# GNN message-passing kernel: three on-chip source selections per chunk instead of two, with the one-hot scratch buffers moved

A Trainium2 kernel in raw Bass, reviewed for correctness before it was run.

## The reference

~~~python
import numpy as np
import jax
import jax.numpy as jnp
def _softmax(x, axis=-1):
    return jax.nn.softmax(x, axis=axis)
def _gelu(x):
    return jax.nn.gelu(x, approximate=True)
def _silu(x):
    return jax.nn.silu(x)
def _sigmoid(x):
    return jax.nn.sigmoid(x)
def _layernorm(x, axis=-1, eps=1e-05):
    m = jnp.mean(x, axis=axis, keepdims=True)
    v = jnp.var(x, axis=axis, keepdims=True)
    return (x - m) / jnp.sqrt(v + eps)
def _scatter_add(tgt, idx, src, axis=0):
    return tgt.at[idx].add(src)
def _segment_sum(src, seg, n):
    return jax.ops.segment_sum(src, seg, n)
kernel_name = 'mk_gnn_preln_d1_gnn_r8_5e6148'
def setup_inputs(seed: int=0):
    np.random.seed(seed)
    _w = jnp.asarray
    def _rec_inputs():
        import jax
        import jax.numpy as jnp
        _gk = jax.random.key(seed)
        x = -0.0005121 + 1.001 * jax.random.normal(jax.random.fold_in(_gk, 1), (12500, 32), jnp.float32)
        src = jax.random.randint(jax.random.fold_in(_gk, 2), (400000,), 0, 12500, jnp.int32)
        dst = jax.random.randint(jax.random.fold_in(_gk, 3), (400000,), 0, 12500, jnp.int32)
        _o = jnp.argsort(dst, stable=True)
        src = src[_o]
        dst = dst[_o]
        edge_attr_16 = 0.00012405 + 0.99998 * jax.random.normal(jax.random.fold_in(_gk, 11), (400000, 16), jnp.float32)
        edge_type_8 = jax.random.randint(jax.random.fold_in(_gk, 13), (400000,), 0, 8, jnp.int32)
        node_type_4 = jax.random.randint(jax.random.fold_in(_gk, 14), (12500,), 0, 4, jnp.int32)
        return (x, src, dst, edge_attr_16, edge_type_8, node_type_4)
    x, src, dst, edge_attr_16, edge_type_8, node_type_4 = _rec_inputs()
    def _L0_gnn_setup():
        import jax, jax.numpy as jnp
        import numpy as np
        N = 12500
        E = 200000
        IN = 32
        OUT = 32
        NT = 4
        ET = 8
        ETE = 16
        ED = 16
        EAE = 16
        SLOPE = 0.2
        def _lrelu(v):
            return jnp.where(v >= 0, v, SLOPE * v)
        key = jax.random.key(seed)
        ks = jax.random.split(key, 10)
        x = jax.random.normal(ks[0], (N, IN), jnp.float32)
        edge_index = jax.random.randint(ks[1], (2, E), 0, N)
        node_type = jax.random.randint(ks[2], (N,), 0, NT)
        edge_type = jax.random.randint(ks[3], (E,), 0, ET)
        edge_attr = jax.random.normal(ks[4], (E, ED), jnp.float32)
        s = 1.0 / np.sqrt(IN)
        hetero_w = jax.random.uniform(ks[5], (NT, IN, OUT), jnp.float32, -s, s)
        hetero_b = jnp.zeros((NT, OUT), jnp.float32)
        edge_type_emb = jax.random.normal(ks[6], (ET, ETE), jnp.float32)
        edge_attr_w = jax.random.normal(ks[7], (ED, EAE), jnp.float32) / np.sqrt(ED)
        att_w = jax.random.normal(ks[8], (2 * OUT + ETE + EAE, 1), jnp.float32) * 0.1
        lin_w = jax.random.normal(ks[9], (OUT + EAE, OUT), jnp.float32) / np.sqrt(OUT + EAE)
        return dict(x=x, edge_attr=edge_attr, hetero_w=hetero_w, hetero_b=hetero_b, edge_type_emb=edge_type_emb, edge_attr_w=edge_attr_w, att_w=att_w, lin_w=lin_w, edge_index=edge_index, node_type=node_type, edge_type=edge_type)
    _L0_gnn_all = _L0_gnn_setup()
    _L0_gnn_in = {k: v for k, v in _L0_gnn_all.items() if k in ('hetero_w', 'hetero_b', 'edge_type_emb', 'edge_attr_w', 'att_w', 'lin_w')}
    del _L0_gnn_all
    return {'x': x, 'src': src, 'dst': dst, 'edge_attr_16': edge_attr_16, 'edge_type_8': edge_type_8, 'node_type_4': node_type_4, 'L0_gnn_hetero_w': _L0_gnn_in['hetero_w'], 'L0_gnn_hetero_b': _L0_gnn_in['hetero_b'], 'L0_gnn_edge_type_emb': _L0_gnn_in['edge_type_emb'], 'L0_gnn_edge_attr_w': _L0_gnn_in['edge_attr_w'], 'L0_gnn_att_w': _L0_gnn_in['att_w'], 'L0_gnn_lin_w': _L0_gnn_in['lin_w']}
def reference(x, src, dst, edge_attr_16, edge_type_8, node_type_4, L0_gnn_hetero_w, L0_gnn_hetero_b, L0_gnn_edge_type_emb, L0_gnn_edge_attr_w, L0_gnn_att_w, L0_gnn_lin_w):
    import jax
    import jax.numpy as jnp
    def _L0_gnn_ref(x, edge_attr, hetero_w, hetero_b, edge_type_emb, edge_attr_w, att_w, lin_w, edge_index, node_type, edge_type):
        import jax, jax.numpy as jnp
        import numpy as np
        N = 12500
        E = 200000
        IN = 32
        OUT = 32
        NT = 4
        ET = 8
        ETE = 16
        ED = 16
        EAE = 16
        SLOPE = 0.2
        def _lrelu(v):
            return jnp.where(v >= 0, v, SLOPE * v)
        xl = jnp.einsum('ni,nio->no', x, hetero_w[node_type]) + hetero_b[node_type]
        src, dst = (edge_index[0], edge_index[1])
        ete = _lrelu(edge_type_emb[edge_type])
        eae = _lrelu(edge_attr @ edge_attr_w)
        x_i = xl[dst]
        x_j = xl[src]
        alpha = _lrelu(jnp.concatenate([x_i, x_j, ete, eae], axis=-1) @ att_w)
        amax = jax.ops.segment_max(alpha, dst, num_segments=N)
        alpha = jnp.exp(alpha - amax[dst])
        denom = jax.ops.segment_sum(alpha, dst, num_segments=N)
        alpha = alpha / (denom[dst] + 1e-16)
        msg = jnp.concatenate([x_j, eae], axis=-1) @ lin_w * alpha
        out = jax.ops.segment_sum(msg, dst, num_segments=N)
        return out
    edge_index = jnp.stack([src, dst])
    h = jnp.maximum(_layernorm(x, axis=-1), 0.0)
    x = x + _L0_gnn_ref(h, edge_attr_16, L0_gnn_hetero_w, L0_gnn_hetero_b, L0_gnn_edge_type_emb, L0_gnn_edge_attr_w, L0_gnn_att_w, L0_gnn_lin_w, edge_index, node_type_4, edge_type_8)
    return x
_drawn_inputs = setup_inputs
def setup_inputs(seed=0):
    import zlib
    import numpy as np
    out = dict(_drawn_inputs(seed))
    spreads = {'L0_gnn_hetero_b': (0.0, 0.1)}
    factors = {'L0_gnn_edge_type_emb': 4.747}
    for name, (base, spread) in spreads.items():
        noise = np.random.default_rng([zlib.crc32(name.encode()), seed]).standard_normal(out[name].shape)
        drawn = base * np.exp(spread * noise) if base else spread * noise
        out[name] = jnp.asarray(drawn.astype(out[name].dtype))
    for name, factor in factors.items():
        out[name] = (out[name] * factor).astype(out[name].dtype)
    return out
~~~

## The kernel before

This version passed the check below.

Parts that the change does not touch are left out, as marked.

~~~python
import concourse.bass as bass
from concourse import mybir
from contextlib import ExitStack
N_NODES = 12500
N_EDGES = 400000
F_IN = 32
F_EDGE = 16
N_NODE_TYPES = 4
N_EDGE_TYPES = 8
SLOPE = 0.2
P = 128
EPP = N_EDGES // P
NPP = -(-N_NODES // P)
N_PAD = P * NPP
T = 25
CHUNKS = EPP // T
U = 5
ITERS = CHUNKS // U
TURN = T // 5
AHEAD = 2
BLOCK = 5
BPC = T // BLOCK
N_BLOCKS = N_EDGES // BLOCK
NO_ROWS = 10
DIGITS = (98, 4, 4, 8, 8)
DIGIT_AT = (0, 98, 102, 106, 114)
KD = sum(DIGITS)
LO = 128
PICK_T = 4
PICKS = -(-T // PICK_T)
SIGNS_AFTER = PICKS - 2
PART_AT = (0, 12, 24, T)
TS = (2, 2, 2, 2, 2)
TS_BEFORE = (0, 2, 4, 6, 8)
TS_ITER = sum(TS)
TSM = max(TS)
SEL = CHUNKS * TSM
G = 5
TG = T // G
YW = F_IN + 2
NG = 7
GN = NPP // NG
VW = F_IN + 1
RW = F_IN + 3
HALF = VW - F_IN // 2
META = 2 * T + 1
BIG = 3.0e38
OUT_OF = -float(2 ** 126)
ROUND = 12582912.0
N7 = 7
NODE_ITERS = NPP // N7
WARM_UP = 14
MB = N7 * N_NODE_TYPES
def gnn_kernel(nc, x, meta, dst_rows, dst_tmajor, type_tmajor, sel_src, row_edges, row_last, edge_attr_t, node_type,
               hetero_wT, hetero_bT, edge_type_emb, edge_attr_w, att_w, lin_w, out):
    fp32, bf16, i32 = mybir.dt.float32, mybir.dt.bfloat16, mybir.dt.int32
    ALU, ACT, AX = mybir.AluOpType, mybir.ActivationFunctionType, mybir.AxisListType
    ds = bass.ds
    table_dram = nc.dram_tensor("table_dram", (N_PAD, YW), fp32, kind="Internal").ap()
    digit_dram = nc.dram_tensor("digit_dram", (len(DIGITS), CHUNKS, T * P), bf16, kind="Internal").ap()
    score_dram = nc.dram_tensor("score_dram", (N_PAD,), fp32, kind="Internal").ap()
    sel_code_dram = nc.dram_tensor("sel_code_dram", (CHUNKS, TSM * P), mybir.dt.float16, kind="Internal").ap()
    rows_dram = nc.dram_tensor("rows_dram", (N_EDGES + N_PAD * BLOCK, RW), fp32, kind="Internal").ap()
    rows_pm = rows_dram[0:N_EDGES, :].rearrange("(p e) f -> p e f", p=P)
    rows_after = rows_dram[1:N_EDGES + 1, :].rearrange("(p e) f -> p e f", p=P)
    node_rows = rows_dram[N_EDGES:N_EDGES + N_PAD * BLOCK, :].rearrange("(p n) f -> p n f", p=P)
    row_blocks = rows_dram.rearrange("(b j) f -> b (j f)", j=BLOCK)
    ctx = ExitStack()
    with ctx:
        def sb(name, shape, dt=fp32):
            return ctx.enter_context(nc.sbuf_tensor(name, shape, dt))
        def sem(name):
            return ctx.enter_context(nc.semaphore(name))
        ident = sb("ident", [P, P])
        part = sb("part", [P, 1])
        free98 = sb("free98", [P, NPP])
        free128 = sb("free128", [P, P])
        half128 = sb("half128", [P, P])
        node_id = sb("node_id", [P, NPP])
        part_group = sb("part_group", [P, NG])
        group_row = sb("group_row", [MB, N7])
        group_sel = sb("group_sel", [MB, N7])
        types8 = sb("types8", [P, N_EDGE_TYPES])
        scores_w = sb("scores_w", [F_IN, YW])
        het_wT = sb("het_wT", [F_IN, P])
        het_bT = sb("het_bT", [F_IN, N_NODE_TYPES])
        node_w = sb("node_w", [P, YW])
        het_bT7 = sb("het_bT7", [F_IN, N7, N_NODE_TYPES])
        node_b = sb("node_b", [MB, YW])
        node_b7 = sb("node_b7", [MB, N7, YW])
        attr_w = sb("attr_w", [G * F_EDGE, G * F_EDGE])
        msg_w = sb("msg_w", [G * F_EDGE, G * VW])
        emb = sb("emb", [P, N_EDGE_TYPES, F_EDGE])
        emb_act = sb("emb_act", [P, N_EDGE_TYPES, F_EDGE])
        att_type = sb("att_type", [P, F_EDGE])
        type_score = sb("type_score", [P, N_EDGE_TYPES])
        parts = sb("parts", [P, 3, NG, VW * GN], bf16)
        x_sb = parts[:].rearrange("p k g m -> p (k g m)").bitcast(fp32)[:, 0:NPP * F_IN].rearrange(
            "p (n f) -> p n f", f=F_IN)
        h = sb("h", [P, NPP, F_IN])
        node_buf = sb("node_buf", [P, NPP * RW])
        table = node_buf[:, 0:NPP * YW].rearrange("p (n f) -> p n f", f=YW)
        def in_node_buf(at, shape, parts=P):
            size = shape[0] * shape[1]
            return node_buf[0:parts, at:at + size].rearrange("p (a b) -> p a b", b=shape[1])
        stat = sb("stat", [P, 4, NPP])
        ntype = sb("ntype", [P, NPP], i32)
        ntype_f = sb("ntype_f", [P, NPP])
        tmask = sb("tmask", [P, NPP, N_NODE_TYPES])
        hm = [sb(f"hm{k}", [P, N7, P]) for k in range(2)]
        hmask = [sb(f"hmask{k}", [P, MB]) for k in range(2)]
        hmT = [sb(f"hmT{k}", [P, N7 * P]) for k in range(2)]
        maskT = [sb(f"maskT{k}", [MB, P]) for k in range(2)]
        s_node = sb("s_node", [P, NPP])
        s_full = sb("s_full", [P, LO])
        s_dst = sb("s_dst", [P, LO])
        lo_digit = [sb(f"lo_digit{k}", [P, LO]) for k in range(3)]
        out_of = sb("out_of", [P, LO])
        row_base = sb("row_base", [P, 6])
        row_code = sb("row_code", [P, 1])
        digit_pen = sb("digit_pen", [P, 3])
        type_col = sb("type_col", [P, 1])
        type_row = sb("type_row", [P, N_EDGE_TYPES])
        dst_f = sb("dst_f", [P, EPP])
        hi_f = sb("hi_f", [P, EPP])
        dst_i = hi_f[:].bitcast(i32)
        meta_sb = [sb(f"meta{u}", [P, META], i32) for u in range(U)]
        attr_sb = [sb(f"attr{u}", [G * F_EDGE, TG * P]) for u in range(U)]
        hib_sb = [sb(f"hib{u}", [P, T * P], bf16) for u in range(U)]
        gath = [sb(f"gath{u}", [P, T, YW]) for u in range(U)]
        rows = [sb(f"rows{u}", [P, T, RW]) for u in range(U)]
        onehot = sb("onehot", [P, -(-EPP // 2)])
        onehot_last = sb("onehot_last", [P, (T - PART_AT[2]) * P])
        digit_i = node_buf[:, 0:EPP].bitcast(i32)
        digit_b = [onehot[:].bitcast(bf16)[:, 0:EPP], *(b[:, 0:EPP] for b in hib_sb[1:])]
        type_i = h[:].rearrange("p n f -> p (n f)")[:, 0:EPP].bitcast(i32)
        eae_s = in_node_buf(0, [2, TG * P // 2], G * F_EDGE)
        eae = in_node_buf(TG * P, [2, TG * P // 2], G * F_EDGE)
        dstc = [sb(f"dstc{u}", [P, T + 1]) for u in range(U)]
        hic = [sb(f"hic{u}", [P, BPC]) for u in range(U)]
        loc = [sb(f"loc{u}", [P, BPC]) for u in range(U)]
        sign_hi = hi_f[:, 0:BPC * P // 2].bitcast(bf16).rearrange("p (t m) -> p t m", m=P)
        sign_lo = hi_f[:, BPC * P // 2:BPC * (P + NPP) // 2].bitcast(bf16).rearrange("p (t m) -> p t m", m=NPP)
        pen = sb("pen", [P, T])
        dscore = sb("dscore", [P, T])
        alpha = sb("alpha", [P, T])
        mrun = sb("mrun", [P, T + 1])
        args = sb("args", [P, 2, T])
        wts = sb("wts", [P, 2, T])
        keep = sb("keep", [P, VW, T + 1])
        sums = sb("sums", [P, VW, T + 1])
        sel_code = sb("sel_code", [P, SEL], mybir.dt.float16)
        sel_node = sb("sel_node", [P, SEL])
        code_sb = [dst_f[:, (NG + u) * (TSM * P // 2):(NG + u + 1) * (TSM * P // 2)].bitcast(mybir.dt.float16)
                   for u in range(U)]
        sel_onehot = dst_f[:, 0:NG * TSM * P // 2].bitcast(bf16).rearrange("p (g e) -> p g e", g=NG)
        onehot_parts = [onehot[:, 0:PART_AT[1] * P], dst_f[:, NG * TSM * P // 2 + U * TSM * P // 2:][:, 0:PART_AT[1] * P], onehot_last[:]]
        sel_mask = sb("sel_mask", [P, TSM, GN])
        sel_prod = h[:].rearrange("p n f -> p (n f)")[:, T * NPP:T * NPP + VW * GN].rearrange("p (f n) -> p f n", n=GN)
        table_group = [table[:, g * GN:(g + 1) * GN, 0:VW].rearrange("p n f -> p f n") for g in range(NG)]
        part_rest = [b[:].rearrange("p a b -> p (a b)")[:, 0:VW * GN].rearrange("p (f n) -> p f n", n=GN)
                     for b in (*rows, *hm)]
        def part_of(k, g):
            return parts[:, k, g, :].rearrange("p (f n) -> p f n", n=GN)
        last_in_buf = [(buf.rearrange("p (n j f) -> p n j f", j=BLOCK, f=RW), n) for buf, n in (
            *((b[:].bitcast(fp32)[:, 0:9 * BLOCK * RW], 9) for b in hib_sb),
            (dst_f[:, 0:17 * BLOCK * RW], 17), (hi_f[:, 0:17 * BLOCK * RW], 17),
            (node_buf[:, 0:19 * BLOCK * RW], 19))][::-1]
        last_at = [sum(n for _, n in last_in_buf[0:k]) for k in range(len(last_in_buf) + 1)]
        is_node = hm[0][:].rearrange("p a b -> p (a b)")[:, 0:NPP * (BLOCK + 1)].rearrange("p (n j) -> p n j", j=BLOCK + 1)
        is_last = hm[1][:].rearrange("p a b -> p (a b)")[:, 0:NPP * BLOCK].rearrange("p (n j) -> p n j", j=BLOCK)
        no_rows = gath[0][:].rearrange("p a b -> p (a b)")[:, 0:NO_ROWS * RW].rearrange("p (n f) -> p n f", f=RW)
        sel_tmp = [h[:].rearrange("p n f -> p (n f)")[:, k * 2 * SEL:(k + 1) * 2 * SEL] for k in range(3)]
        differ = sb("differ", [P, P], bf16)
        sign_sums = sb("sign_sums", [P, NPP])
        sign_parts = sb("sign_parts", [P, 3, NPP], bf16)
        cnt = sb("cnt", [P, NPP])
        pos = sb("pos", [P, NPP], i32)
        redge_i = sb("redge_i", [P, 4], i32)
        redge = sb("redge", [P, 4])
        rlast_i = sb("rlast_i", [P, P], i32)
        rlast = sb("rlast", [P, P])
        head = sb("head", [P, 8])
        head_idx = sb("head_idx", [P, 2], i32)
        own = sb("own", [P, RW])
        tails = sb("tails", [P, RW])
        contrib = sb("contrib", [P, P])
        mtail = sb("mtail", [P, P])
        wtail = sb("wtail", [P, P])
        wtailT = sb("wtailT", [P, P])
        fix = sb("fix", [P, 4])
        joined = sb("joined", [P, RW])
        scale = sb("scale", [P, 2, NPP])
        falls = sb("falls", [P, 2])
        unsorted = sb("unsorted", [P, 1])
        unsorted_i = sb("unsorted_i", [P, 1], i32)
        before_me = sb("before_me", [P, P])
        tile_rows = sb("tile_rows", [P, RW])
        next_row = sb("next_row", [P, 2])
        mg = sb("mg", [P, 8])
        merge_idx = sb("merge_idx", [P, 2], i32)
        def bank(name, n=1):
            return ctx.enter_context(nc.psum_tensor(name, [P, n, 512], fp32))
        ps_attr = bank("ps_attr", 2)
        ps_msg = bank("ps_msg", 2)
        ps_pick = bank("ps_pick", 2)
        ps_misc = bank("ps_misc", 2)
        ps_sel = ps_misc[:, 0, 0:VW * GN]
        terms = ps_misc[:, 1, 0:HALF * (T + 1)].rearrange("p (f t) -> p f t", t=T + 1)
        halves = ((0, F_IN // 2), (F_IN // 2, VW))
        ps_signs = ps_pick[:, 1, 0:NPP]
        msg_parts = [(ps_msg[:, b, 0:n * VW].rearrange("p (t f) -> p t f", f=VW), slice(3 * G * b, 3 * G * b + n))
                     for b, n in enumerate((3 * G, 2 * G))]
        ps_hmT = [ps_attr, ps_pick]
        weights_in = sem("weights_in")
        zeroed = sem("zeroed")
        diag_in = sem("diag_in")
        x_in = sem("x_in")
        dst_in = sem("dst_in")
        consts = sem("consts")
# ... lines 221 to 317 left out
        def selected(i, u):
            return i * TS_ITER + TS_BEFORE[u]
        def start_at_one(eng, *sems):
            for s in sems:
# ... lines 322 to 327 left out
        def _(sp):
# ... lines 329 to 364 left out
            sp.dma_start(type_i, type_tmajor).then_inc(type_in, 16)
            sp.dma_start(dst_f[:].bitcast(i32), dst_rows).then_inc(dst_in, 16)
            sp.wait_ge(s_node_out, 16)
            sp.dma_start(s_full[0:DIGITS[0], :], score_dram.rearrange("(p n) -> p n", n=LO)).then_inc(s_full_in, 16)
# ... lines 369 to 414 left out
        def _(pool):
# ... lines 416 to 432 left out
            def gather_chunk(i, u, first):
                c = i * U + u - AHEAD
                phases = ((picked, count(c * PICKS + 2)), (picked, count(c * PICKS + 4)), (picked, count(c * PICKS + 7)),
                          (msg_added, count(c + 1)), (sums_ready, count(c + 1)))
                pool.wait_ge(meta_in[u], (i + 1) * 16)
                pool.sem_inc(gather_turns, 1)
                for k, (phase, reached) in enumerate(phases):
                    if not first:
                        pool.wait_ge(phase, reached)
                        pool.sem_inc(gather_turns, 1)
                    for t in range(k * TURN, min((k + 1) * TURN, T - TS[u])):
                        nc.gpsimd.indirect_dma_start(
                            gath[u][:, t, :], None, table_dram,
# ... lines 446 to 486 left out
        def _(act):
# ... lines 488 to 505 left out
            act.wait_ge(tab_sb, NODE_ITERS + 2)
            for g in range(NG):
                nc.scalar.copy(part_of(0, g), table_group[g]).then_inc(part_copied, 1)
            for g in range(NG):
                act.wait_ge(rest_ready, g + 1)
                nc.scalar.copy(part_of(1, g), part_rest[g]).then_inc(part_copied, 1)
            for g in range(NG):
                act.wait_ge(rest_ready, NG + g + 1)
                last = nc.scalar.copy(part_of(2, g), part_rest[g])
            last.then_inc(parts_ready, 1)
# ... lines 516 to 518 left out
            def scale_attr(c):
                act.wait_ge(attr_mm, c + 1)
                act.wait_ge(eae_ready, count(c))
                nc.scalar.mul(eae_s, ps_attr[0:G * F_EDGE, :, 0:TG * P // 2], SLOPE).then_inc(eae_scaled, 1)
            def chunk(i, u, final):
                c = i * U + u
                act.wait_ge(places_ready, c + 1)
# ... lines 526 to 539 left out
                nc.scalar.copy(keep[:, :, 1:T + 1], wts[:, 1:2, :].broadcast_to([P, VW, T])).then_inc(
                    keep_ready, 1)
                if not final:
                    scale_attr(c + 1)
                act.wait_ge(sums_ready, count(c + 1))
# ... lines 545 to 565 left out
        def _(pe):
# ... lines 567 to 576 left out
            def transposes(n, k):
                pe.wait_ge(hm_ready, n + 1)
                if not isinstance(n, int) or n:
                    pe.wait_ge(hmT_sb, n)
                    pe.wait_ge(maskT_sb, n)
# ... lines 582 to 599 left out
            for _ in range(WARM_UP):
                nc.tensor.matmul(ps_pick[:, 0, 0:512], zeros[:, 0:P], zeros[:, 0:512], start=True, stop=True)
            transposes(0, 0)
            with pe.Fori(0, NODE_ITERS // 2 - 1) as i:
                transposes(i * 2 + 1, 1)
                products(i * 2, 0)
                transposes(i * 2 + 2, 0)
                products(i * 2 + 1, 1)
            transposes(NODE_ITERS - 1, 1)
            products(NODE_ITERS - 2, 0)
            products(NODE_ITERS - 1, 1)
            pe.wait_ge(falls_ready, 1)
            nc.tensor.matmul(ps_misc[:, 0, 0:1], before_me[:], falls[:, 0:1], start=True, stop=True).then_inc(
                falls_mm, 1)
            pe.wait_ge(s_parts, 1)
            pe.wait_ge(diag_in, 3 * G * 16)
            def select(i, u, j):
                pe.wait_ge(sel_onehot_ready if j else sel_first_ready, i * U + u + 1)
                pe.wait_ge(sel_read, count(selected(i, u) + j))
                for g in range(NG):
                    for k in range(3):
                        last = nc.tensor.matmul(ps_sel, sel_onehot[:, g, j * P:(j + 1) * P],
                                                parts[:, k, g, :], start=(g == 0 and k == 0),
                                                stop=(g == NG - 1 and k == 2))
                last.then_inc(sel_mm, 1)
            def dst_scores(c, g):
                pe.wait_ge(onehot_ready, c + 1)
                pe.wait_ge(picked, count(c * PICKS + (g - 1 if g else 0)))
                if g == 1:
                    pe.wait_ge(signs_summed, count(c))
                for t in range(g * PICK_T, min(T, (g + 1) * PICK_T)):
                    j = t - g * PICK_T
                    k = t // PART_AT[1]
                    at = (t - PART_AT[k]) * P
                    last = nc.tensor.matmul(ps_pick[:, g % 2, j * LO:(j + 1) * LO],
                                            onehot_parts[k][0:KD, at:at + P], s_dst[0:KD, :],
                                            start=True, stop=True)
                last.then_inc(pick_mm, 1)
            def attr_product(i, u):
                pe.wait_ge(attr_in[u], (i + 1) * 16)
                for b in range(2):
                    last = nc.tensor.matmul(ps_attr[0:G * F_EDGE, b, 0:TG * P // 2], attr_w[:],
                                            attr_sb[u][:, b * (TG * P // 2):(b + 1) * (TG * P // 2)],
                                            start=True, stop=True)
                last.then_inc(attr_mm, 1)
            def chunk(i, u, final):
                c = i * U + u
                after = (i if u < U - 1 else i + 1, (u + 1) % U)
                dst_scores(c, 0)
                dst_scores(c, 1)
                if not final:
                    select(*after, 0)
                dst_scores(c, 2)
                dst_scores(c, 3)
                pe.wait_ge(eae_ready, count(c + 1))
                if not final:
                    attr_product(*after)
                pe.wait_ge(msg_used, count(2 * c))
                eae_flat = eae.rearrange("k a b -> k (a b)")
                for g in range(TG):
                    last = nc.tensor.matmul(ps_msg[:, g // 3, g % 3 * G * VW:(g % 3 + 1) * G * VW],
                                            eae_flat[:, g * P:(g + 1) * P], msg_w[:], start=True, stop=True)
                last.then_inc(msg_mm, 1)
                for g in range(4, PICKS):
                    dst_scores(c, g)
                pe.wait_ge(signs_ready, c + 1)
                pe.wait_ge(picked, count(c * PICKS + SIGNS_AFTER + 1))
                for t in range(BPC):
                    last = nc.tensor.matmul(ps_signs, sign_hi[:, t, :], sign_lo[:, t, :], start=(t == 0),
                                            stop=(t == BPC - 1))
                last.then_inc(signs_mm, 1)
                if not final:
                    select(*after, 1)
            attr_product(0, 0)
            pe.wait_ge(parts_ready, 1)
            for j in range(TS[0]):
                select(0, 0, j)
            with pe.Fori(0, ITERS - 1) as i:
                for u in range(U):
                    chunk(i, u, False)
            for u in range(U):
                chunk(ITERS - 1, u, u == U - 1)
            pe.wait_ge(sign_parts_ready, 1)
            for k in range(3):
                last = nc.tensor.matmul(ps_misc[:, 1, 0:NPP], differ[:], sign_parts[:, k, :], start=(k == 0),
                                        stop=(k == 2))
            last.then_inc(differ_mm, 1)
            flag = is_unsorted(pe)
            with pe.If(flag < 1):
                pe.wait_ge(tails_in, 16)
                pe.wait_ge(head_idx_ready, 1)
                nc.tensor.transpose(ps_misc[:, 0, 0:P], mtail[:], ident[:]).then_inc(mtail_mm, 1)
                pe.wait_ge(texp_done, 1)
                nc.tensor.transpose(ps_misc[:, 0, P:2 * P], wtail[:], ident[:]).then_inc(wtailT_mm, 1)
                pe.wait_ge(wtailT_sb, 1)
                nc.tensor.matmul(ps_misc[:, 0, 2 * P:2 * P + VW], wtailT[:], tails[:, 0:VW], start=True,
                                 stop=True).then_inc(tsum_mm, 1)
            with pe.If(flag >= 1):
                with pe.Fori(0, EPP) as t:
                    pe.wait_ge(merge_keys, t + 1)
                    nc.tensor.transpose(ps_misc[:, 0, 0:P], mtail[:], ident[:])
                    nc.tensor.transpose(ps_misc[:, 0, P:2 * P], contrib[:], ident[:]).then_inc(merge_keys_mm, 1)
                    pe.wait_ge(merge_exp, t + 1)
                    nc.tensor.transpose(ps_misc[:, 1, 0:P], wtail[:], ident[:]).then_inc(merge_wT_mm, 1)
                    pe.wait_ge(merge_wT_sb, t + 1)
                    nc.tensor.matmul(ps_misc[:, 1, 2 * P:2 * P + VW], wtailT[:], tile_rows[:, 0:VW], start=True,
                                     stop=True).then_inc(merge_sum_mm, 1)
        @block.vector
        def _(dve):
            v = nc.vector
            dve.sem_inc(tab_sb, 2)
            start_at_one(dve, maskT_sb, eae_ready, signs_summed, picked, msg_added, msg_used, sums_ready, sel_read)
            steps = [0]
            def done(ins, at=0):
                steps[0] += 1
                ins.then_inc(dve_step, 1)
                dve.wait_ge(dve_step, at + steps[0])
            def step(ins):
                steps[0] += 1
                ins.then_inc(dve_step, 1)
                return steps[0]
            def need(k, at):
                dve.wait_ge(dve_step, at + k)
            def stage(own_steps):
                taken = [0]
                def stage_done(ins, at=0):
                    taken[0] += 1
                    ins.then_inc(own_steps, 1)
                    dve.wait_ge(own_steps, at + taken[0])
                return stage_done
            def dst_first(u):
                return dstc[u][:, 1:T + 1].rearrange("p (a b) -> p a b", b=BLOCK)[:, :, 0]
            placed = [0]
            def place(n, i, u, at=0):
                if n == 0:
                    dve.wait_ge(meta_in[u], (i + 1) * 16)
# ... lines 736 to 813 left out
            v.tensor_copy(s_node[:], table[:, :, F_IN + 1]).then_inc(s_node_ready, 1)
            for g in range(NG):
                dve.wait_ge(part_copied, g + 1)
                v.tensor_tensor(part_rest[g], table_group[g], part_of(0, g), ALU.subtract).then_inc(rest_ready, 1)
            for g in range(NG):
                dve.wait_ge(part_copied, NG + g + 1)
                v.tensor_tensor(part_rest[g], part_rest[g], part_of(1, g), ALU.subtract).then_inc(rest_ready, 1)
            dve.wait_ge(dst_in, 32)
# ... lines 822 to 874 left out
            done(v.tensor_copy(rlast[:], rlast_i[:]))
            done(v.tensor_copy(hi_f[:], dst_f[:].bitcast(i32)))
            v.memset(before_me[:], 1.0)
            done(v.scalar_tensor_tensor(dst_f[:, 0:EPP - 1], hi_f[:, 0:EPP - 1], 1.0, hi_f[:, 1:EPP], ALU.mult,
                                        ALU.is_gt, accum_out=falls[:, 0:1]))
            done(v.tensor_tensor(falls[:, 1:2], redge[:, 2:3], redge[:, 0:1], ALU.is_gt))
# ... lines 881 to 883 left out
            v.tensor_copy(unsorted_i[:], unsorted[:]).then_inc(unsorted_ready, 1)
            v.tensor_scalar(dst_f[:], hi_f[:], redge[:, 0:1], 0.0, ALU.is_equal, ALU.add,
                            accum_out=head[:, 0:1]).then_inc(head_counted, 1)
            dve.wait_ge(head_counted, 1)
# ... lines 888 to 898 left out
            done(v.scalar_tensor_tensor(contrib[:], rlast[:], redge[:, 0:1], contrib[:], ALU.is_equal, ALU.mult))
            def select_onehots(u, tiles, ready):
                for g in range(NG):
                    last = v.tensor_scalar(sel_onehot[:, g, tiles], code_sb[u][:, tiles], part_group[:, g:g + 1],
                                           None, ALU.is_equal)
                last.then_inc(ready, 1)
            def select_first(i, u):
                c = i * U + u
                dve.wait_ge(code_in[u], (i + 1) * 16)
                if not isinstance(c, int) or c:
                    dve.wait_ge(sel_mm, count(selected(i, u) - TS[u - 1] + 1))
                select_onehots(u, slice(0, P), sel_first_ready)
            def select_others(i, u):
                c = i * U + u
                dve.wait_ge(sel_mm, count(selected(i, u)))
                select_onehots(u, slice(P, TS[u] * P), sel_onehot_ready)
                return step(v.tensor_tensor(sel_mask[:], sel_node[:, ds(c * TSM, TSM)].unsqueeze(2).broadcast_to(
                    [P, TSM, GN]), free98[:, 0:GN].unsqueeze(1).broadcast_to([P, TSM, GN]), ALU.is_equal))
            def take_product(i, u, j):
                dve.wait_ge(sel_mm, count(selected(i, u) + j + 1))
                v.tensor_tensor(sel_prod, ps_sel.rearrange("p (f n) -> p f n", n=GN),
                                sel_mask[:, j:j + 1, :].broadcast_to([P, VW, GN]), ALU.mult).then_inc(sel_read, 1)
            def take_sum(i, u, j):
                dve.wait_ge(sel_read, count(selected(i, u) + j + 1))
                return step(v.tensor_reduce(gath[u][:, T - 1 - j, 0:VW], sel_prod, AX.X, ALU.add))
            def picks(c, g):
                dve.wait_ge(pick_mm, count(c * PICKS + g + 1))
                tiles = slice(g * PICK_T, min(T, (g + 1) * PICK_T))
                n = tiles.stop - tiles.start
                v.tensor_reduce(dscore[:, tiles], ps_pick[:, g % 2, 0:n * LO].rearrange("p (t m) -> p t m", m=LO),
                                AX.X, ALU.max).then_inc(picked, 1)
            def sum_signs(c):
                dve.wait_ge(signs_mm, count(c + 1))
                dve.wait_ge(signs_summed, count(c))
                v.tensor_tensor(sign_sums[:], sign_sums[:], ps_signs, ALU.add).then_inc(signs_summed, 1)
            def dst_onehot(i, u):
                dve.wait_ge(hib_in[u], (i + 1) * 16 * len(DIGITS))
                for k, part_of_it in enumerate(onehot_parts):
                    tiles = slice(PART_AT[k] * P, PART_AT[k + 1] * P)
                    last = v.tensor_scalar(part_of_it[0:KD, :], hib_sb[u][0:KD, tiles], row_code[0:KD, :], None,
                                           ALU.is_equal)
                last.then_inc(onehot_ready, 1)
            def chunk(i, u, at, final):
                c = i * U + u
                after = (i if u < U - 1 else i + 1, (u + 1) % U)
                k_pen = step(v.tensor_tensor(pen[:], dstc[u][:, 1:T + 1], dstc[u][:, 0:T], ALU.is_equal))
                picks(c, 0)
                need(k_pen, at)
                step(v.tensor_scalar(pen[:], pen[:], BIG, BIG, ALU.mult, ALU.subtract))
                picks(c, 1)
                dve.wait_ge(eae_scaled, c + 1)
                dve.wait_ge(msg_mm, count(c))
                v.tensor_tensor(eae, eae_s, ps_attr[0:G * F_EDGE, :, 0:TG * P // 2], ALU.max).then_inc(
                    eae_ready, 1)
                if not final:
                    k_sel = select_others(*after)
                    need(k_sel, at)
                    take_product(*after, 0)
                picks(c, 2)
                if not final:
                    take_sum(*after, 0)
                    if not isinstance(i, int) or c + 2 < CHUNKS:
                        select_first(i if u < U - 2 else i + 1, (u + 2) % U)
                for g in range(3, PICKS):
                    picks(c, g)
                if not final:
                    dst_onehot(*after)
                dve.wait_ge(gathered[u], (i + 1) * (16 * (T - TS[u])))
                dve.wait_ge(msg_mm, count(c + 1))
                for part_of_it, tiles in msg_parts:
                    last = v.tensor_tensor(part_of_it, gath[u][:, tiles, 0:VW], part_of_it, ALU.add)
                last.then_inc(msg_added, 1)
                step(v.tensor_copy(mrun[:, 0:1], mrun[:, T:T + 1]))
                dve.wait_ge(msg_added, count(c + 1))
                dve.wait_ge(picked, count((c + 1) * PICKS))
                for part_of_it, tiles in msg_parts:
                    last = v.tensor_tensor(alpha[:, tiles], part_of_it[:, :, F_IN], dscore[:, tiles], ALU.add)
                k = step(last)
                need(k, at)
                k = step(v.scalar_tensor_tensor(alpha[:], alpha[:], SLOPE, alpha[:], ALU.mult, ALU.max))
                need(k, at)
                k = step(v.tensor_tensor_scan(mrun[:, 1:T + 1], pen[:], alpha[:], mrun[:, 0:1], ALU.add, ALU.max))
                if not final:
                    place(0, *after, at)
                need(k, at)
                k = step(v.tensor_tensor(args[:, 1, :], mrun[:, 0:T], pen[:], ALU.add))
                v.tensor_tensor(args[:, 0, :], alpha[:], mrun[:, 1:T + 1], ALU.subtract)
                need(k, at)
                v.tensor_tensor(args[:, 1, :], args[:, 1, :], mrun[:, 1:T + 1], ALU.subtract).then_inc(
                    args_ready, 1)
                if not final:
                    place(1, *after, at)
                sum_signs(c)
                dve.wait_ge(sums_ready, count(c))
                if not final:
                    place(2, *after, at)
                    place(3, *after, at)
                for n, (f0, f1) in enumerate(halves):
                    fn = min(f1, F_IN)
                    v.tensor_copy(terms[:, 0:f1 - f0, 0:1], sums[:, f0:f1, T:T + 1])
                    if n == 0:
                        dve.wait_ge(exp_done, c + 1)
                    else:
                        v.tensor_copy(terms[:, F_IN - f0, 1:T + 1], wts[:, 0, :])
                    for part_of_it, tiles in msg_parts:
                        last = v.tensor_tensor(
                            terms[:, 0:fn - f0, 1 + tiles.start:1 + tiles.stop].rearrange("p f t -> p t f"),
                            part_of_it[:, :, f0:fn], wts[:, 0, tiles].unsqueeze(2).broadcast_to(
                                [P, tiles.stop - tiles.start, fn - f0]), ALU.mult)
                    last.then_inc(msg_used, 1)
                    if n == 0:
                        dve.wait_ge(keep_ready, c + 1)
                        dve.wait_ge(rows_sums, count(c))
                    dve.wait_ge(msg_used, count(2 * c + n + 1))
                    last = v.tensor_tensor_scan(sums[:, f0:f1, :].rearrange("p f t -> p (f t)"),
                                                keep[:, f0:f1, :].rearrange("p f t -> p (f t)"),
                                                terms[:, 0:f1 - f0, :].rearrange("p f t -> p (f t)"), 0.0, ALU.mult, ALU.add)
                    if n == 0:
                        need(step(last), at)
                last.then_inc(sums_ready, 1)
                if not final:
                    take_product(*after, 1)
                    take_sum(*after, 1)
            dve.wait_ge(table_out, 16)
            select_first(0, 0)
            need(select_others(0, 0), 0)
            dst_onehot(0, 0)
            for j in range(TS[0]):
                take_product(0, 0, j)
                need(take_sum(0, 0, j), 0)
            select_first(0, 1)
            before = steps[0]
            STEPS = U * 12 + TS_ITER
# ... lines 1032 to 1075 left out
            with dve.If(flag >= 1):
# ... lines 1077 to 1079 left out
                STEPS = 14
# ... lines 1081 to 1140 left out
def kernel(x, src, dst, edge_attr_16, edge_type_8, node_type_4, L0_gnn_hetero_w, L0_gnn_hetero_b,
# ... lines 1142 to 1154 left out
    row_edges = np.stack([rows[:, 0], rows[:, -1], np.concatenate([none, rows[:-1, -1]]),
                          np.concatenate([rows[1:, 0], none])], axis=1)
    attr = np.asarray(edge_attr_16).reshape(P, CHUNKS, TG, G, F_EDGE).transpose(3, 4, 1, 2, 0)
    sel = src.reshape(P, CHUNKS, T)[:, :, :T - 1 - TSM:-1]
    arrays = {
        "x_in": np.concatenate([x, np.zeros((pad, F_IN), x.dtype)]).reshape(P, NPP, F_IN),
# ... lines 1161 to 1166 left out
        "row_last_in": rows[:, -1],
        "edge_attr_t_in": attr.reshape(G * F_EDGE, CHUNKS, TG * P),
        "node_type_in": np.concatenate([node_type, np.zeros((pad,), node_type.dtype)]).reshape(P, NPP),
        "hetero_wT_in": np.asarray(L0_gnn_hetero_w).transpose(2, 0, 1).reshape(F_IN, N_NODE_TYPES * F_IN),
# ... lines 1171 to 1178 left out
    for name in list(arrays):
        arrays[name] = np.ascontiguousarray(arrays[name])
        args.append(nc.dram_tensor(name, arrays[name].shape, mybir.dt.from_np(arrays[name].dtype),
                                   kind="ExternalInput").ap())
    out = nc.dram_tensor("out_dram", (P, NPP, F_IN), mybir.dt.float32, kind="ExternalOutput").ap()
# ... lines 1184 to 1187 left out
~~~

## The change

Each 25-tile chunk fetches most source rows by indirect DMA and produces the last `TS[u]` tiles on chip, by one-hot matmuls against the bf16-split table in `parts`. The change raises `TS` from 2 to 3, so each chunk issues one indirect gather fewer. The third selection is spread over the chunk: TensorE issues selections 0, 1 and 2 at three points, and VectorE takes the extra result between `picks`. The larger `sel_onehot` and `code_sb` fill more of `dst_f`, so the second and third destination one-hot parts move into the unused tail of `node_buf`, and `onehot_last` is dropped.

~~~diff
--- before.py
+++ after.py
@@ -29,10 +29,10 @@
 PICK_T = 4
 PICKS = -(-T // PICK_T)
 SIGNS_AFTER = PICKS - 2
 PART_AT = (0, 12, 24, T)
-TS = (2, 2, 2, 2, 2)
-TS_BEFORE = (0, 2, 4, 6, 8)
+TS = (3, 3, 3, 3, 3)
+TS_BEFORE = (0, 3, 6, 9, 12)
 TS_ITER = sum(TS)
 TSM = max(TS)
 SEL = CHUNKS * TSM
 G = 5
@@ -129,9 +129,8 @@
         hib_sb = [sb(f"hib{u}", [P, T * P], bf16) for u in range(U)]
         gath = [sb(f"gath{u}", [P, T, YW]) for u in range(U)]
         rows = [sb(f"rows{u}", [P, T, RW]) for u in range(U)]
         onehot = sb("onehot", [P, -(-EPP // 2)])
-        onehot_last = sb("onehot_last", [P, (T - PART_AT[2]) * P])
         digit_i = node_buf[:, 0:EPP].bitcast(i32)
         digit_b = [onehot[:].bitcast(bf16)[:, 0:EPP], *(b[:, 0:EPP] for b in hib_sb[1:])]
         type_i = h[:].rearrange("p n f -> p (n f)")[:, 0:EPP].bitcast(i32)
         eae_s = in_node_buf(0, [2, TG * P // 2], G * F_EDGE)
@@ -153,9 +152,11 @@
         sel_node = sb("sel_node", [P, SEL])
         code_sb = [dst_f[:, (NG + u) * (TSM * P // 2):(NG + u + 1) * (TSM * P // 2)].bitcast(mybir.dt.float16)
                    for u in range(U)]
         sel_onehot = dst_f[:, 0:NG * TSM * P // 2].bitcast(bf16).rearrange("p (g e) -> p g e", g=NG)
-        onehot_parts = [onehot[:, 0:PART_AT[1] * P], dst_f[:, NG * TSM * P // 2 + U * TSM * P // 2:][:, 0:PART_AT[1] * P], onehot_last[:]]
+        onehot_parts = [onehot[:, 0:PART_AT[1] * P],
+                        *(node_buf[:, 2 * TG * P + (k0 - PART_AT[1]) * P:2 * TG * P + (k1 - PART_AT[1]) * P]
+                          for k0, k1 in zip(PART_AT[1:], PART_AT[2:]))]
         sel_mask = sb("sel_mask", [P, TSM, GN])
         sel_prod = h[:].rearrange("p n f -> p (n f)")[:, T * NPP:T * NPP + VW * GN].rearrange("p (f n) -> p f n", n=GN)
         table_group = [table[:, g * GN:(g + 1) * GN, 0:VW].rearrange("p n f -> p f n") for g in range(NG)]
         part_rest = [b[:].rearrange("p a b -> p (a b)")[:, 0:VW * GN].rearrange("p (f n) -> p f n", n=GN)
@@ -659,8 +660,10 @@
                 for g in range(TG):
                     last = nc.tensor.matmul(ps_msg[:, g // 3, g % 3 * G * VW:(g % 3 + 1) * G * VW],
                                             eae_flat[:, g * P:(g + 1) * P], msg_w[:], start=True, stop=True)
                 last.then_inc(msg_mm, 1)
+                if not final:
+                    select(*after, 1)
                 for g in range(4, PICKS):
                     dst_scores(c, g)
                 pe.wait_ge(signs_ready, c + 1)
                 pe.wait_ge(picked, count(c * PICKS + SIGNS_AFTER + 1))
@@ -668,9 +671,9 @@
                     last = nc.tensor.matmul(ps_signs, sign_hi[:, t, :], sign_lo[:, t, :], start=(t == 0),
                                             stop=(t == BPC - 1))
                 last.then_inc(signs_mm, 1)
                 if not final:
-                    select(*after, 1)
+                    select(*after, 2)
             attr_product(0, 0)
             pe.wait_ge(parts_ready, 1)
             for j in range(TS[0]):
                 select(0, 0, j)
@@ -958,9 +961,13 @@
                 if not final:
                     take_sum(*after, 0)
                     if not isinstance(i, int) or c + 2 < CHUNKS:
                         select_first(i if u < U - 2 else i + 1, (u + 2) % U)
-                for g in range(3, PICKS):
+                picks(c, 3)
+                if not final:
+                    take_product(*after, 1)
+                    k_take = take_sum(*after, 1)
+                for g in range(4, PICKS):
                     picks(c, g)
                 if not final:
                     dst_onehot(*after)
                 dve.wait_ge(gathered[u], (i + 1) * (16 * (T - TS[u])))
~~~

## The check

The check is the build for the chip, then a run in the instruction-level simulator with its race detector on. The run must end, and the outputs must be finite and agree with the reference within bounds. The ways it can end:

A. it passes
B. a data race: two accesses to the same memory (SBUF, PSUM or DRAM) that nothing orders, a PSUM bank conflict among them
C. a semaphore race: a wait that different increments can meet, or an increment or clear that is not ordered with a wait and can change what the wait sees
D. deadlock or hang: instructions wait on each other for ever, whether the build finds the cycle, the simulator stops, or the run times out
E. NaN or inf turns up in an output or on the way
F. wrong values: finite, but they differ from the reference by more than the check allows
G. a read of memory that was never written or still holds another tile's data, or an access out of bounds
H. the build refuses the kernel: no space, an operand or instruction that the hardware rules do not allow, or a check of the builder such as low-precision accumulation
I. the chip stops the program with an error

## The review, before the run

**Space and aliases**
- `dst_f` has 3125 columns. `sel_onehot` takes 7·192 = 1344 and `code_sb` ends at 12·192 = 2304. The old part 1 would have ended at 3840, so the move is needed.
- `node_buf` has 3430 columns. `eae_s` is 0:640 and `eae` is 640:1280. The new parts are 1280:2816 and 2816:2944. They do not overlap.
- `table` and `digit_i` also live in `node_buf`, but `dst_onehot(0, 0)` comes after `dve.wait_ge(table_out, 16)` and the VectorE set-up.
- `sel_tmp` ends at 3·750 = 2250, below `sel_prod` at 2450.
- SBUF grows by 250 + 500 + 56 − 512, about 294 bytes per partition. The visible tensors sum to about 204 KB of the roughly 208 KiB usable, so it should fit.
- `dst_onehot(*after)` follows every `picks` of the chunk, so TensorE has finished reading the old one-hots.

**Semaphore counts**
- `selected` gives 0, 3, 6, 9, 12 with 15 per trip.
- TensorE raises `sel_mm` three times per chunk. VectorE raises `sel_read` three times: one early, one in the middle, one at the end.
- There are three `take_sum` steps per chunk, which agrees with `STEPS = U * 12 + TS_ITER`.
- No wait lacks its increment. `select(*after, 1)` needs only the early `take_product` and `select_others`, and both come before VectorE blocks on it. No deadlock.
- `select_first` and `select_others` still wait for the selections that read the tiles they overwrite.
- Pool gathers t = 0..21, and `gathered` is waited at 16·22 per trip.

**Which selection each take consumes**
TensorE issues `select(*after, 0)`, `select(*after, 1)` and now `select(*after, 2)`. VectorE takes 0, then 1 after `picks(c, 3)`. The tail of `chunk` is not in the diff and still reads `take_product(*after, 1)` and `take_sum(*after, 1)`. Selection 2 is never named there. The totals balance only because 1 is taken twice.

Take chunk c = 0, after = (0, 1), `selected` = 3:
- TensorE starts `select(*after, 2)` once `sel_read` reaches count(5), which the middle take supplies. It then writes `ps_sel` with 21 matmuls and raises `sel_mm` to count(6).
- The tail take waits for `sel_mm` at count(3 + 1 + 1) = count(5), which selection 1 already reached. It does not wait for selection 2.
- The other VectorE waits in between (`signs_mm`, `exp_done`, `keep_ready`, `rows_sums`, its own steps) are not raised after selection 2. `signs_mm` is raised just before it.

So VectorE's read of `ps_misc[:, 0, 0:462]` and TensorE's write of the same columns are unordered. The PSUM page of the Trainium skill ("PSUM — Partial Sum Buffer") says two engines on one bank and quadrant at once are a collision. This place deserves the least trust.

**Second consequence**
`gath[u][:, 22, :]` is neither gathered (t stops at 21) nor written by a take in the loop. Only the prologue's `for j in range(TS[0])` fills it, for u = 0. In chunk (0, 1), `v.tensor_tensor(part_of_it, gath[u][:, tiles, 0:VW], ...)` would read never-written bytes of `gath[1]`. Tile 23 would be overwritten with a product under the wrong mask. Both come after the unordered access at the end of chunk (0, 0).

**`sel_prod` reuse**
The middle `take_product(*after, 1)` overwrites `sel_prod` after `take_sum(*after, 0)` reads it, with no `need` between. Only `picks(c, 3)` and TensorE waits separate them, and TensorE's selection 1 depends on `sel_read`, not on that sum's step. The prologue guards the same reuse with `need(take_sum(0, 0, j), 0)`. `k_take` is assigned and never used. If the detector requires a wait within one engine, this is an earlier race of the same class.

**Numerics**
The three-way bf16 split and the dtypes are unchanged.

Chances: A 0.01, B 0.74, C 0.02, D 0.01, E 0.08, F 0.05, G 0.07, H 0.02, I 0.00.

Forecast: B

## The result

The version failed with a data race.

~~~text
RaceCondition: Single-core race (core 0)
WRITE(h) without proper synchronization with prior op READ(h) which is DVE instruction #216, but this WRITE is only synchronized with DVE instructions through #214.
Prior Instruction I-4101 : DVE TensorReduce wait:S[sel_read]>=R[DVE_tmp_4092] out=[dt.float32@gath1_set+816:[[850, 128], [1, 33]]] in=[dt.float32@h_set+2450:[[3136, 128], [14, 33], [1, 14]]] op=AluOpType.add axis=AxisListType.X  update:S[dve_step]++1
Current Instruction I-4122 : DVE TensorTensor wait:S[sel_mm]>=R[DVE_tmp_4119] out=[dt.float32@h_set+2450:[[3136, 128], [1, 462]]] in=[dt.float32@ps_misc_set:[[1024, 128], [1, 462]], dt.float32@sel_mask_set+14:[[42, 128], [0, 33], [1, 14]]] op=AluOpType.mult  update:S[sel_read]++1
~~~

## The repair

A later version passed the same check. Against the failing version:

~~~diff
--- before.py
+++ after.py
@@ -953,23 +953,24 @@
                 dve.wait_ge(msg_mm, count(c))
                 v.tensor_tensor(eae, eae_s, ps_attr[0:G * F_EDGE, :, 0:TG * P // 2], ALU.max).then_inc(
                     eae_ready, 1)
                 if not final:
                     k_sel = select_others(*after)
                     need(k_sel, at)
                     take_product(*after, 0)
                 picks(c, 2)
                 if not final:
-                    take_sum(*after, 0)
+                    k_take = take_sum(*after, 0)
                     if not isinstance(i, int) or c + 2 < CHUNKS:
                         select_first(i if u < U - 2 else i + 1, (u + 2) % U)
                 picks(c, 3)
                 if not final:
+                    need(k_take, at)
                     take_product(*after, 1)
                     k_take = take_sum(*after, 1)
                 for g in range(4, PICKS):
                     picks(c, g)
                 if not final:
                     dst_onehot(*after)
                 dve.wait_ge(gathered[u], (i + 1) * (16 * (T - TS[u])))
                 dve.wait_ge(msg_mm, count(c + 1))
                 for part_of_it, tiles in msg_parts:
@@ -1018,20 +1019,21 @@
                         dve.wait_ge(rows_sums, count(c))
                     dve.wait_ge(msg_used, count(2 * c + n + 1))
                     last = v.tensor_tensor_scan(sums[:, f0:f1, :].rearrange("p f t -> p (f t)"),
                                                 keep[:, f0:f1, :].rearrange("p f t -> p (f t)"),
                                                 terms[:, 0:f1 - f0, :].rearrange("p f t -> p (f t)"), 0.0, ALU.mult, ALU.add)
                     if n == 0:
                         need(step(last), at)
                 last.then_inc(sums_ready, 1)
                 if not final:
-                    take_product(*after, 1)
-                    take_sum(*after, 1)
+                    need(k_take, at)
+                    take_product(*after, 2)
+                    take_sum(*after, 2)
             dve.wait_ge(table_out, 16)
             select_first(0, 0)
             need(select_others(0, 0), 0)
             dst_onehot(0, 0)
             for j in range(TS[0]):
                 take_product(0, 0, j)
                 need(take_sum(0, 0, j), 0)
             select_first(0, 1)
             before = steps[0]
~~~

## Which parts matter

Each of these was run through the same check:

- only the part of the repair at lines 962 to 962 (from `take_sum(*after, 0)`) of the failing version: failed with a data race, as before
- only the part of the repair at lines 1027 to 1028 (from `take_product(*after, 1)`) of the failing version: failed with a data race, as before
- the repair without its part at lines 967 to 967 (from `take_product(*after, 1)`) of the failing version: failed with a data race, as before
- the repair without its part at lines 1027 to 1028 (from `take_product(*after, 1)`) of the failing version: failed with a data race ("PsumBankConflict: PSUM bank conflict (core 0): DVE READ(ps_misc) and the earlier PE WRITE(ps_misc) both use PSUM bank 6, partitions 0-31, and nothing orders them: the earlier instruction is PE instruction #406 and engine DVE is only synchronized with PE instructions through #385. Two engines may not access one 2048-byte PSUM bank within the same 32-partition quadrant at the same time, reads included and whether or not their bytes overlap (here partitions 0-127 on PE and 0-127 on DVE): the bank is one single-ported RAM per partition and the hardware does ")

## Why

**What the message names.** The write is a TensorTensor into `h_set+2450`, which is `sel_prod`, and its mask operand is `sel_mask_set+14`. One mask tile is `GN` = 14 wide, so j = 1. The earlier read is a TensorReduce with output `gath1_set+816`. A row of `gath` is `YW` = 34 wide and 816 / 34 = 24 = `T - 1 - 0`, so j = 0 for u = 1.

The pair is therefore `take_sum(*after, 0)` and the new middle `take_product(*after, 1)`, in a chunk with u = 0. At the tail, the preceding sum would have written tile 23, at offset 782. The message gives no loop trip. The first trip fits, because the prologue handles (0, 0) and the first chunk handles (0, 1).

**Why nothing orders them.** All selections share the single buffer `sel_prod`. `take_sum` waits for `sel_read`, which its own product raised, and then reads the buffer. Its completion is counted only on `dve_step`.

Between that sum and the middle product, VectorE runs `select_first` and `picks(c, 3)`. Their waits are on `code_in`, `sel_mm` and `pick_mm`, and none is on `dve_step`. The middle product then waits for selection 1 on `sel_mm`. TensorE starts selection 1 once `sel_read` shows that product 0 is done, and product 0 comes before the sum.

The message's numbers agree. In code order, `take_product(*after, 0)`, `picks(c, 2)` and `take_sum(*after, 0)` are consecutive VectorE instructions. If the sum is #216, the product is #214, and that is exactly how far the write is synchronised.

The old code was safe because its second product came at the tail. By then `need(k, at)` on the `alpha` steps had waited for a `dve_step` count that cannot be reached until the earlier sum has finished.

**A second, independent fault.** TensorE now issues selections 0, 1 and 2, but the tail still read `take_product(*after, 1)` and `take_sum(*after, 1)`. Its wait on `sel_mm` is already met by selection 1, so `ps_sel` is read while selection 2 may be writing it. Selection 2 is 7 · 3 = 21 matmuls. The conflict reported without lines 1027 to 1028 lies between PE #406 and a VectorE stream synchronised through #385, also 21 apart. This fits #385 being the last sign matmul, the one that raises `signs_mm`.

**What the repair does.**
- `k_take = take_sum(*after, 0)` keeps the step number, and `need(k_take, at)` before the middle product waits for it. Without the wait, the race is as before. With only the assignment, it is also as before. The two lines cure the race together: the wait is on the completion of the very read that must finish.
- `take_product(*after, 2)` and `take_sum(*after, 2)` at the tail cure the second fault, because VectorE now waits for the third `sel_mm` increment. They also fill tile 22. On their own they leave the first race in place, and the repair without them ends in the bank conflict.
- The tail's `need(k_take, at)` looks redundant by the counting above, since the `alpha` waits already cover that sum. Removing it alone was not run.

**What is not settled.** The runs do not show which values, or NaN from the unfilled tile 22, would have come out had the detector let the kernel continue.

## On a chip

The reported `sel_prod` race is not shown to do harm: the Trainium skill's page "VectorE: DVE Perf Modes" measures same-engine stale reads after a write, which one intervening VectorE instruction removed, and here a write follows a read with at least `picks(c, 3)` between them. The tail's unordered read of `ps_sel` would do harm where it overlaps selection 2, since by the skill's page "PSUM — Partial Sum Buffer" such a collision raises an error and mostly returns wrong data to the reader. Even without an overlap, no take in the loop fills tile 22, which the chunk then reads. Neither was run on a chip.

## The review in hindsight

The forecast of a data race was right, and its main argument names a real fault: the repair without lines 1027 to 1028 ends in the PSUM bank conflict that the review derived from the tail still taking selection 1.

It was not the fault that stopped the check. The review found that one too, then left it conditional: "If the detector requires a wait within one engine, this is an earlier race of the same class." The code gave strong evidence on the condition. The kernel waits on its own VectorE work throughout: `need(k_pen, at)` between two instructions on `pen`, the wait on `sel_read` inside `take_sum`, and `need(take_sum(0, 0, j), 0)` in the prologue. The last guards this very reuse of `sel_prod`, a read followed by a write. The review quoted it, and also noted that `k_take` was never used. Since the middle take runs before the tail take in every chunk that has them, the least trust belonged there.

One small slip: "Only `picks(c, 3)` and TensorE waits separate them" leaves out `select_first`, which also stands between them. It does not change the result, because it waits only on `code_in` and `sel_mm`.

## What to carry to other kernels

When a produce-and-consume pair is moved earlier in a hand-synchronised loop, list the waits that used to stand between the last read of its scratch buffer and the next write; the ordering may have come from unrelated steps in between. This detector also asks for a wait or an explicit drain between two VectorE instructions when one writes what the other reads or writes, write after read included. When a round is added, check the index that every consumer uses, those outside the diff included: a duplicated index can keep all the semaphore totals balanced while a wait is met by the wrong increment.
